# A change to a kernel

A Trainium2 kernel in Tile for eight cores. Each change is traced through the code before it is run; then its result is given, and at the end why.

## The inputs

From the reference program:

~~~python
kernel_name = 'mk_xattn_ffn_d1_seqx_r4_129f37'
~~~

The reference program's inputs, by name, type and shape, before any split over the cores:

~~~text
x: bfloat16 [4, 512, 512]
ctx_1024: bfloat16 [4, 512, 256]
L0_xattn_Wq: bfloat16 [128, 256]
L0_xattn_bq: bfloat16 [128]
L0_xattn_Wk: bfloat16 [128, 256]
L0_xattn_bk: bfloat16 [128]
L0_ffn_gate_cp: bfloat16 [8134]
L0_ffn_up_cp: bfloat16 [8134]
L0_ffn_down_cp: bfloat16 [8134]
~~~

## The kernel

This version passes the check below.

~~~python
import math
import ml_dtypes
import numpy as np
import concourse.bass as bass
from concourse import mybir
BF = mybir.dt.bfloat16
F32 = mybir.dt.float32
U8 = mybir.dt.uint8
U32 = mybir.dt.uint32
I32 = mybir.dt.int32
ACT = mybir.ActivationFunctionType
ALU = mybir.AluOpType
AX = mybir.AxisListType
N_CTRL = 8134
N_FLAT = 1048576
INTER = 2048
HID = 512
SIZES = (3, 3, 3, 3, 3, 1)
NG = len(SIZES)
MW = 8
MD = 20
CATMULL = ((0.0, -0.5, 1.0, -0.5), (1.0, 0.0, -2.5, 1.5), (0.0, 0.5, 2.0, -1.5), (0.0, 0.0, -0.5, 0.5))
def input_shard_spec():
    return {
        "x": (("core_a", "core_b"), "hbm", None),
        "ctx_1024": (("core_a", "core_b"), None, None),
    }
def _taylor(k, x):
    p = np.polynomial.polynomial.Polynomial(CATMULL[k])
    return np.stack([(p.deriv(d) if d else p)(x) / math.factorial(d) for d in range(4)], 0)
def _tables():
    bf = ml_dtypes.bfloat16
    t = np.linspace(0.0, N_CTRL - 1.0, N_FLAT, dtype=np.float64)
    tw = t.reshape(INTER, HID)
    cw = np.floor(tw[:, 0]).astype(np.int64)
    nw = np.floor(tw).astype(np.int64) - cw[:, None]
    dw = tw[:, 0] - cw
    perm = np.argsort(dw, kind="stable")
    L = np.zeros((HID, NG, 128))
    nodes_g = []
    pos = 0
    for g, s in enumerate(SIZES):
        rows = perm[pos : pos + 128 * s]
        pos += 128 * s
        lo, hi = nw[rows].min(0), nw[rows].max(0)
        nodes = []
        h = 0
        while h < HID:
            if lo[h] != hi[h]:
                L[h, g, len(nodes)] = 1.0
                nodes.append(h)
                h += 1
                continue
            e = h
            while e < HID and lo[e] == hi[e] == lo[h]:
                e += 1
            m = e - h
            if m <= 4:
                nd = np.arange(h, e)
            else:
                c = (np.cos(np.pi * (np.arange(4)[::-1] + 0.5) / 4) / np.cos(np.pi / 8) + 1) / 2 * (m - 1)
                nd = h + np.unique(np.round(c).astype(int))
            xs = np.arange(h, e, dtype=np.float64)
            for a in range(len(nd)):
                v = np.ones(m)
                for b in range(len(nd)):
                    if b != a:
                        v *= (xs - nd[b]) / (nd[a] - nd[b])
                L[h:e, g, len(nodes) + a] = v
            nodes += list(nd)
            h = e
        assert len(nodes) <= 128
        nodes_g.append(np.array(nodes))
    L = L - L.mean(0, keepdims=True)
    gw = np.zeros((8, 2, MW, 4, 2, 2, 2, 128))
    maskw = np.zeros((8, 128, 256), np.uint8)
    tab = np.zeros((8, 128, 32), np.uint32)
    group_of = [g for g, s in enumerate(SIZES) for _ in range(s)]
    f32bits = lambda v: np.float32(v).view(np.uint32)
    end_w = 0
    for r in range(8):
        for tl in range(2):
            tile = 2 * r + tl
            rows = perm[tile * 128 : tile * 128 + 128]
            nodes = nodes_g[group_of[tile]]
            center = dw[rows].mean()
            n = nw[rows][:, nodes]
            lo = n.min(0)
            assert (n.max(0) - lo).max() <= 1
            maskw[r, : len(nodes), tl * 128 : tl * 128 + 128] = (n - lo).T
            for side in range(2):
                seg = lo + side
                x = center + t[nodes] - seg
                for m in range(MW):
                    for k in range(4):
                        sel = seg + k == m
                        co = _taylor(k, x) * sel
                        for w in range(2):
                            gw[r, w, m, :, w, tl, side, : len(nodes)] += co
            start = np.clip(cw[rows] - 1, 0, N_CTRL - MW)
            tab[r, :, tl] = start
            sh = cw[rows] - 1 - start
            tab[r, :, 4 + tl] = sh == -1
            tab[r, :, 6 + tl] = sh > 0
            assert sh.min() >= -1
            if sh.max() > 0:
                end_w = int(sh.max())
                assert (sh > 0).sum() == 1
            for d in range(4):
                tab[r, :, 12 + 4 * tl + d] = f32bits((dw[rows] - center) ** d)
    th = t.reshape(HID, INTER)
    cd = np.floor(th[:, 0]).astype(np.int64)
    dd = th[:, 0] - cd
    ti = t[:INTER][perm]
    lo = np.floor(ti).astype(np.int64)
    nd_ = np.floor(th).astype(np.int64)[:, perm] - cd[:, None] - lo[None]
    assert nd_.min() >= 0 and nd_.max() <= 1
    gd = np.zeros((MD, 4, 16, 2, 128))
    for side in range(2):
        seg = lo + side
        x = 0.5 + ti - seg
        for k in range(4):
            co = _taylor(k, x)
            for m in range(MD):
                gd[m, :, :, side, :] += (co * (seg + k == m)).reshape(4, 16, 128)
    maskd = np.zeros((8, 128, 16, 64), np.uint8)
    end_d = 0
    for r in range(8):
        hs = np.arange(64 * r, 64 * r + 64)
        maskd[r] = nd_[hs].reshape(64, 16, 128).transpose(2, 1, 0)
        start = np.clip(cd[hs] - 1, 0, N_CTRL - MD)
        tab[r, :64, 2] = start
        sh = cd[hs] - 1 - start
        assert sh.min() >= -1
        tab[r, :64, 8] = sh == -1
        tab[r, :64, 9] = sh > 0
        if sh.max() > 0:
            end_d = int(sh.max())
            assert (sh > 0).sum() == 1
        for d in range(4):
            tab[r, :64, 20 + d] = f32bits((dd[hs] - 0.5) ** d)
    return dict(
        L=np.ascontiguousarray(L.reshape(4, 128, NG, 128).transpose(1, 0, 2, 3)).astype(bf),
        gw=gw.reshape(8, 2 * MW * 4, 8, 128).astype(bf),
        maskw=maskw,
        tab=np.ascontiguousarray(tab.transpose(1, 0, 2)),
        gd=gd.reshape(MD * 4, 32, 128).astype(bf),
        maskd=maskd.reshape(8, 128, 1024),
        ident=np.eye(128).astype(bf),
        end_w=end_w,
        end_d=end_d,
        group_of=group_of,
    )
def kernel(tc, ins, outs):
    nc = tc.nc
    T = _tables()
    cst = {k: nc.inline_tensor(T[k], name="tbl_" + k) for k in ("L", "gw", "maskw", "tab", "gd", "maskd", "ident")}
    vpid = nc.vector.partition_id()
    ET_ = mybir.EngineType
    with tc.sbuf_pool(name="sb", bufs=1) as sb, tc.psum_pool(name="ps", bufs=6) as ps, tc.psum_pool(name="pd", bufs=1) as pd:
        with tc.manual_schedule(engines={ET_.PE, ET_.DVE, ET_.Activation}):
            _body(tc, ins, outs, T, cst, vpid, sb, ps, pd)
def _body(tc, ins, outs, T, cst, vpid, sb, ps, pd):
    nc = tc.nc
    group_of = T["group_of"]
    out = outs[0]
    eps = 1e-5
    def bank(dtype=F32):
        return ps.tile([128, 512 if dtype == F32 else 1024], dtype, name="bank", tag="bank")
    def one(ap):
        return ap.rearrange("a p f -> (a p) f")
    def sem_dep(dma, g):
        tc.add_manual_dep(dma.ins, g.ins.name, mybir.DependencyInfo(mybir.DependencyClass.Sync, mybir.DependencyReason.DATA), reason="pace")
    x = sb.tile([128, 2, 512], BF, name="x")
    nc.scalar.dma_start(out=x[:], in_=ins["x"].rearrange("a (t p) d -> p (a t) d", p=128))
    ctx = sb.tile([128, 4, 256], BF, name="ctx")
    nc.sync.dma_start(out=ctx[:], in_=ins["ctx_1024"].rearrange("a (q p) c -> p (a q) c", p=128))
    ident = sb.tile([128, 128], BF, name="ident")
    nc.scalar.dma_start(out=ident[:], in_=cst["ident"][:, :])
    wqk = sb.tile([128, 2, 256], BF, name="wqk")
    bqk = sb.tile([128, 2], BF, name="bqk")
    taball = sb.tile([128, 8, 32], U32, name="taball")
    nc.sync.dma_start(out=taball[:], in_=cst["tab"][:, :, :])
    nc.scalar.dma_start(out=wqk[:, 1], in_=ins["L0_xattn_Wk"][:, :])
    nc.sync.dma_start(out=wqk[:, 0], in_=ins["L0_xattn_Wq"][:, :])
    nc.scalar.preload_act_table_set("natural_log_exp_and_others")
    nc.sync.dma_start(out=bqk[:, 1:2], in_=ins["L0_xattn_bk"].rearrange("(p o) -> p o", o=1))
    nc.sync.dma_start(out=bqk[:, 0:1], in_=ins["L0_xattn_bq"].rearrange("(p o) -> p o", o=1))
    pid = nc.sync.partition_id()
    gw = sb.tile([64, 8, 128], BF, name="gw")
    nc.sync.dma_start(out=gw[:], in_=cst["gw"][bass.ds(pid, 1), :, :, :].rearrange("a p w r -> (a p) w r"))
    maskw = sb.tile([128, 256], U8, name="maskw")
    nc.sync.dma_start(out=maskw[:], in_=one(cst["maskw"][bass.ds(pid, 1), :, :]))
    tab = sb.tile([128, 32], U32, name="tab")
    tabf = tab[:].bitcast(F32)
    rawW = sb.tile([128, 2, 2, MW], BF, name="rawW")
    rawD = sb.tile([64, MD], BF, name="rawD")
    Lc = sb.tile([128, 4, NG, 128], BF, name="Lc")
    gd = sb.tile([80, 32, 128], BF, name="gd")
    maskd = sb.tile([128, 1024], U8, name="maskd")
    def gathers():
        nc.vector.tensor_copy(tab[:], taball[:, bass.ds(vpid, 1), :].rearrange("p a k -> p (a k)"))
        gs = []
        for tl in range(2):
            for w, nm in enumerate(("L0_ffn_gate_cp", "L0_ffn_up_cp")):
                gs.append(nc.gpsimd.indirect_dma_start(
                    out=rawW[:, tl, w, :], out_offset=None,
                    in_=ins[nm].rearrange("(n o) -> n o", o=1),
                    in_offset=bass.IndirectOffsetOnAxis(ap=tab[:, tl : tl + 1], axis=0)))
        nc.gpsimd.indirect_dma_start(
            out=rawD[:], out_offset=None,
            in_=ins["L0_ffn_down_cp"].rearrange("(n o) -> n o", o=1),
            in_offset=bass.IndirectOffsetOnAxis(ap=tab[:64, 2:3], axis=0))
        for q in range(4):
            ld = nc.sync.dma_start(out=Lc[:, q], in_=cst["L"][:, q, :, :])
            if q > 1:
                sem_dep(ld, gs[q - 2])
        for q in range(4):
            ld = nc.sync.dma_start(out=gd[:, q * 8 : q * 8 + 8], in_=cst["gd"][:, q * 8 : q * 8 + 8, :])
            sem_dep(ld, gs[min(q + 1, 3)])
        nc.sync.dma_start(out=maskd[:], in_=one(cst["maskd"][bass.ds(pid, 1), :, :]))
    cmine = sb.tile([128, 2, 256], BF, name="cmine")
    call = sb.tile([128, 8, 2, 256], BF, name="call")
    dmine = sb.tile([128, 1024], BF, name="dmine")
    dall = sb.tile([128, 8, 16, 64], BF, name="dall")
    omine = sb.tile([128, 2, 512], BF, name="omine")
    oall = sb.tile([128, 8, 2, 512], BF, name="oall")
    identf = sb.tile([128, 128], F32, name="identf")
    epst = sb.tile([128, 1], F32, name="epst")
    nc.vector.memset(epst[:], eps)
    warm = sb.tile([128, 512], BF, name="warm")
    nc.vector.memset(warm[:], 0.0)
    w_ps = bank()
    for _ in range(7):
        nc.tensor.matmul(w_ps[:], lhsT=warm[:, :128], rhs=warm[:], start=True, stop=True)
    def rsqrt(dst, src, nm):
        lnv = sb.tile([128, src.shape[-1]], F32, name="lnv" + nm)
        nc.scalar.activation(lnv[:], src, ACT.Ln, bias=epst[:])
        nc.scalar.activation(dst, lnv[:], ACT.Exp, scale=-0.5)
    mv1 = sb.tile([128, 2, 2], F32, name="mv1")
    rs1 = sb.tile([128, 2], F32, name="rs1")
    for t in range(2):
        st = sb.tile([128, 6], F32, name=f"sta{t}")
        nc.vector.bn_stats(st[:], x[:, t])
        nc.vector.bn_aggr(mv1[:, t], st[:])
    rsqrt(rs1[:], mv1[:, :, 1], "a")
    gathers()
    cT = sb.tile([128, 1024], BF, name="cT")
    cT_ps = bank(BF)
    for c in range(2):
        for q in range(4):
            nc.tensor.transpose(cT_ps[:, c * 512 + q * 128 : c * 512 + q * 128 + 128], ctx[:, q, c * 128 : c * 128 + 128], ident[:])
    nc.vector.tensor_copy(cT[:, :512], cT_ps[:, :512])
    nc.scalar.copy(cT[:, 512:], cT_ps[:, 512:])
    wT_ps = bank(BF)
    for w in (1, 0):
        for c in range(2):
            nc.tensor.transpose(wT_ps[:, (w * 2 + c) * 128 : (w * 2 + c) * 128 + 128], wqk[:, w, c * 128 : c * 128 + 128], ident[:])
    wT = sb.tile([128, 512], BF, name="wT")
    nc.vector.tensor_copy(wT[:], wT_ps[:, :512])
    qk = [None, None]
    qk_ps = [None, None]
    for w in (1, 0):
        qk_ps[w] = bank()
        for c in range(2):
            nc.tensor.matmul(qk_ps[w][:], lhsT=wT[:, (w * 2 + c) * 128 : (w * 2 + c) * 128 + 128], rhs=cT[:, c * 512 : c * 512 + 512], start=c == 0, stop=c == 1)
    tn = sb.tile([128, 2, 512], BF, name="tn")
    for t in range(2):
        nc.vector.tensor_scalar(out=tn[:, t], in0=x[:, t], scalar1=mv1[:, t, 0:1], scalar2=rs1[:, t : t + 1], op0=ALU.subtract, op1=ALU.mult)
    for w in (1, 0):
        p_ = qk_ps[w]
        s_ = sb.tile([128, 512], BF, name=f"qk{w}")
        nc.vector.tensor_scalar(out=s_[:, :256], in0=p_[:, :256], scalar1=bqk[:, w : w + 1], scalar2=None, op0=ALU.add)
        nc.scalar.activation(s_[:, 256:], p_[:, 256:], ACT.Identity, bias=bqk[:, w : w + 1])
        qk[w] = s_
    tT = sb.tile([128, 4, 256], BF, name="tT")
    xT = sb.tile([128, 4, 256], BF, name="xT")
    xps = {}
    def xtrans(src, nm):
        xps[nm] = bank(BF)
        for q in range(4):
            for t in range(2):
                nc.tensor.transpose(xps[nm][:, q * 256 + t * 128 : q * 256 + t * 128 + 128], src[:, t, q * 128 : q * 128 + 128], ident[:])
    def xevac(dst, nm, half, eng):
        dv = dst[:].rearrange("p q l -> p (q l)")
        hs = slice(half * 512, half * 512 + 512)
        (nc.vector.tensor_copy if eng else nc.scalar.copy)(dv[:, hs], xps[nm][:, hs])
    def edge_fix(raw, wt, fa, fb, e, m):
        nc.vector.tensor_copy(wt, raw)
        def bc(f, k):
            return f.unsqueeze(3).to_broadcast([*wt.shape[:3], k])
        nc.vector.copy_predicated(wt[:, :, :, 1:m], bc(fa, m - 1), raw[:, :, :, 0 : m - 1])
        if e:
            nc.vector.copy_predicated(wt[:, :, :, 0 : m - e], bc(fb, m - e), raw[:, :, :, e:m])
        if e > 1:
            nc.vector.copy_predicated(wt[:, :, :, m - e : m - 1], bc(fb, e - 1), raw[:, :, :, m - 1 : m].to_broadcast([*wt.shape[:3], e - 1]))
    uW = sb.tile([128, 2, 64], BF, name="uW")
    uT = sb.tile([64, 256], BF, name="uT")
    wt = sb.tile([128, 2, 2, MW], BF, name="wtW")
    def w_coef():
        edge_fix(rawW[:], wt[:], tab[:, 4:6].unsqueeze(2).to_broadcast([128, 2, 2]), tab[:, 6:8].unsqueeze(2).to_broadcast([128, 2, 2]), T["end_w"], MW)
        for tl in range(2):
            nc.vector.tensor_tensor(
                out=uW[:, tl].rearrange("p (a d) -> p a d", d=4),
                in0=wt[:, tl].rearrange("p w m -> p (w m)").unsqueeze(2).to_broadcast([128, 16, 4]),
                in1=tabf[:, 12 + 4 * tl : 16 + 4 * tl].unsqueeze(1).to_broadcast([128, 16, 4]),
                op=ALU.mult)
    def w_trans():
        uT_ps = bank(BF)
        for tl in range(2):
            nc.tensor.transpose(uT_ps[:64, tl * 128 : tl * 128 + 128], uW[:, tl], ident[:])
        nc.vector.tensor_copy(uT[:], uT_ps[:64, :256])
    def w_mul():
        cps = [bank(), bank()]
        for side in range(2):
            for w in range(2):
                for tl in range(2):
                    nc.tensor.matmul(cps[side][:, w * 256 + tl * 128 : w * 256 + tl * 128 + 128],
                                     lhsT=gw[:, w * 4 + tl * 2 + side, :], rhs=uT[:, tl * 128 : tl * 128 + 128], start=True, stop=True)
        nc.scalar.copy(cmine[:].rearrange("p w i -> p (w i)"), cps[0][:])
        nc.vector.copy_predicated(cmine[:], maskw[:].unsqueeze(1).to_broadcast([128, 2, 256]), cps[1][:].rearrange("p (w i) -> p w i", w=2))
        cc.remote_dma_broadcast_einops(call[:].rearrange("p r w i -> p r (w i)"), cmine[:].rearrange("p w i -> p (w i)"), remote_sem=cc.sems[0], repeat="R p f -> S p R f")
        cc.wait_inc(cc.sems[0], 16, acquire=[call[:]])
    wtD = sb.tile([64, 1, 1, MD], BF, name="wtD")
    uD = sb.tile([64, MD, 4], BF, name="uD")
    uDT = sb.tile([80, 64], BF, name="uDT")
    def d_coef():
        edge_fix(rawD[:].unsqueeze(1).unsqueeze(1), wtD[:], tab[:64, 8:9].unsqueeze(2), tab[:64, 9:10].unsqueeze(2), T["end_d"], MD)
        nc.vector.tensor_tensor(
            out=uD[:], in0=wtD[:, 0, 0, :].unsqueeze(2).to_broadcast([64, MD, 4]),
            in1=tabf[:64, 20:24].unsqueeze(1).to_broadcast([64, MD, 4]), op=ALU.mult)
    def d_trans():
        uDT_ps = bank(BF)
        nc.tensor.transpose(uDT_ps[:80, :64], uD[:].rearrange("p m d -> p (m d)"), ident[:64, :64])
        nc.vector.tensor_copy(uDT[:], uDT_ps[:80, :64])
    def d_mul(half):
        dps = [bank(), bank()]
        for side in range(2):
            for t8 in range(8):
                nc.tensor.matmul(dps[side][:, t8 * 64 : t8 * 64 + 64], lhsT=gd[:, (half * 8 + t8) * 2 + side, :], rhs=uDT[:], start=True, stop=True)
        sl = slice(half * 512, half * 512 + 512)
        nc.scalar.copy(dmine[:, sl], dps[0][:])
        nc.vector.copy_predicated(dmine[:, sl], maskd[:, sl], dps[1][:])
        cc.remote_dma_broadcast_einops(dall[:, :, half * 8 : half * 8 + 8, :].rearrange("p r t h -> p r (t h)"), dmine[:, sl], remote_sem=cc.sems[1 + half], repeat="R p f -> S p R f")
        cc.wait_inc(cc.sems[1 + half], 16, acquire=[dall[:, :, half * 8 : half * 8 + 8, :]])
    E = sb.tile([128, 4, 512], BF, name="E")
    ET = sb.tile([128, 4, 512], BF, name="ET")
    nmax = sb.tile([128, 4], F32, name="nmax")
    rsum = sb.tile([128, 4], F32, name="rsum")
    rinv = sb.tile([128, 4], F32, name="rinv")
    x2T = sb.tile([128, 4, 256], BF, name="x2T")
    st2 = sb.tile([128, 2, 4, 6], F32, name="st2")
    acc = [pd.tile([128, 512], F32, name=f"acc{t}") for t in range(2)]
    eb = {}
    def energy(q):
        eb[q] = bank()
        nc.tensor.matmul(eb[q][:], lhsT=qk[0][:, q * 128 : q * 128 + 128], rhs=qk[1][:], start=True, stop=True)
    def emax(q):
        nc.vector.tensor_reduce(out=nmax[:, q : q + 1], in_=eb[q][:], axis=AX.X, op=ALU.max, negate=True)
    def eexp(q):
        nc.scalar.activation(E[:, q], eb[q][:], ACT.Exp, bias=nmax[:, q : q + 1], accum_out=rsum[:, q : q + 1])
    def erec(q):
        nc.vector.reciprocal(rinv[:, q : q + 1], rsum[:, q : q + 1])
    tb = {}
    def transp(q):
        tb[q] = bank(BF)
        for j in range(4):
            nc.tensor.transpose(tb[q][:, j * 128 : j * 128 + 128], E[:, q, j * 128 : j * 128 + 128], ident[:])
    def tevac(q):
        nc.scalar.copy(ET[:, q, :], tb[q][:, :512])
    mb = {}
    def xmul(q):
        mb[q] = bank()
        for j in range(4):
            nc.tensor.matmul(mb[q][:, :256], lhsT=ET[:, q, j * 128 : j * 128 + 128], rhs=tT[:, j, :], start=j == 0, stop=j == 3)
    def xadd(q):
        nc.vector.scalar_tensor_tensor(out=x2T[:, q], in0=mb[q][:, :256], scalar=rinv[:, q : q + 1], in1=xT[:, q], op0=ALU.mult, op1=ALU.add)
    def x2(q):
        for t in range(2):
            nc.tensor.matmul(acc[t][:, q * 128 : q * 128 + 128], lhsT=x2T[:, q, t * 128 : t * 128 + 128], rhs=ident[:], start=q == 0, stop=False, skip_group_check=True)
    def bn(q):
        for t in range(2):
            nc.vector.bn_stats(st2[:, t, q], acc[t][:, q * 128 : q * 128 + 128])
    zb = []
    def zmul(q):
        if not zb:
            zb.extend(bank() for _ in range(3))
        for g in range(NG):
            nc.tensor.matmul(zb[g // 2][:, (g % 2) * 256 : (g % 2) * 256 + 256], lhsT=Lc[:, q, g, :], rhs=x2T[:, q], start=q == 0 and g % 2 == 0, stop=q == 3, skip_group_check=True)
    with tc.collective(replica_groups=[list(range(8))], shared_outs=[call[:], dall[:], oall[:]], sems=6) as cc:
        energy(0)
        energy(1)
        emax(0)
        xtrans(tn, "t")
        eexp(0)
        xevac(tT, "t", 0, 1)
        xevac(tT, "t", 1, 0)
        emax(1)
        transp(0)
        energy(2)
        erec(0)
        tevac(0)
        eexp(1)
        xtrans(x, "x")
        emax(2)
        xevac(xT, "x", 0, 1)
        xmul(0)
        transp(1)
        erec(1)
        energy(3)
        tevac(1)
        xevac(xT, "x", 1, 0)
        eexp(2)
        xadd(0)
        emax(3)
        xmul(1)
        x2(0)
        w_coef()
        w_trans()
        transp(2)
        erec(2)
        xadd(1)
        tevac(2)
        eexp(3)
        bn(0)
        w_mul()
        xmul(2)
        x2(1)
        transp(3)
        erec(3)
        xadd(2)
        bn(1)
        tevac(3)
        nc.scalar.copy(identf[:], ident[:])
        zmul(0)
        xmul(3)
        x2(2)
        xadd(3)
        zmul(1)
        bn(2)
        x2(3)
        zmul(2)
        bn(3)
        zmul(3)
        mv2 = sb.tile([128, 2, 2], F32, name="mv2")
        rs2 = sb.tile([128, 2], F32, name="rs2")
        for t in range(2):
            nc.vector.bn_aggr(mv2[:, t], st2[:, t].rearrange("p q s -> p (q s)"))
        rsqrt(rs2[:], mv2[:, :, 1], "b")
        r_ps = bank()
        rbc = sb.tile([128, 256], F32, name="rbc")
        for t in range(2):
            nc.tensor.matmul(r_ps[:, t * 128 : t * 128 + 128], lhsT=rs2[:, t : t + 1].to_broadcast([128, 128]), rhs=identf[:], start=True, stop=True)
        nc.scalar.copy(rbc[:], r_ps[:, :256])
        nc.scalar.preload_act_table_set("silu_and_others")
        d_coef()
        d_trans()
        Z = sb.tile([128, NG, 256], BF, name="Z")
        for t in range(2):
            for b in range(3):
                nc.vector.tensor_tensor(
                    out=Z[:, b * 2 : b * 2 + 2, t * 128 : t * 128 + 128],
                    in0=zb[b][:].rearrange("p (g l) -> p g l", g=2)[:, :, t * 128 : t * 128 + 128],
                    in1=rbc[:, t * 128 : t * 128 + 128].unsqueeze(1).to_broadcast([128, 2, 128]), op=ALU.mult)
        d_mul(0)
        d_mul(1)
        def finish(t2, lo, hi, sem):
            mid = (lo + hi) // 2
            nc.vector.tensor_copy(omine[:, t2, lo:mid], acc[t2][:, lo:mid])
            nc.scalar.copy(omine[:, t2, mid:hi], acc[t2][:, mid:hi])
            cc.remote_dma_broadcast_einops(oall[:, :, t2, lo:hi], omine[:, t2, lo:hi], remote_sem=cc.sems[sem], repeat="R p f -> S p R f")
            cc.wait_inc(cc.sems[sem], 16, acquire=[oall[:, :, t2, lo:hi]])
            nc.sync.dma_start(out=out.rearrange("b (hh t p) d -> t p (b hh) d", hh=2, t=2)[t2][:, :, lo:hi], in_=oall[:, :, t2, lo:hi])
        it = {}
        def gate_up(t2, s):
            gu = [bank(), bank()]
            for w in range(2):
                for t4 in range(4):
                    t = s * 4 + t4
                    nc.tensor.matmul(gu[w][:, t4 * 128 : t4 * 128 + 128], lhsT=call[:, t // 2, w, (t % 2) * 128 : (t % 2) * 128 + 128], rhs=Z[:, group_of[t], t2 * 128 : t2 * 128 + 128], start=True, stop=True)
            sl = sb.tile([128, 512], BF, name="silu", bufs=3)
            it[t2, s] = sb.tile([128, 512], BF, name=f"inter{t2}{s}")
            nc.scalar.activation(sl[:], gu[0][:], ACT.Silu)
            nc.vector.tensor_tensor(out=it[t2, s][:], in0=gu[1][:], in1=sl[:], op=ALU.mult)
        def down(t2, s, lo, hi):
            for t in range(s * 4, s * 4 + 4):
                nc.tensor.matmul(acc[t2][:, lo:hi], lhsT=it[t2, s][:, (t % 4) * 128 : (t % 4) * 128 + 128], rhs=dall[:, lo // 64 : hi // 64, t, :], start=False, stop=t == 15, skip_group_check=True)
        for s in range(4):
            gate_up(0, s)
        down(0, 0, 0, 512)
        gate_up(1, 0)
        down(0, 1, 0, 512)
        gate_up(1, 1)
        down(0, 2, 0, 512)
        gate_up(1, 2)
        down(0, 3, 0, 512)
        finish(0, 0, 512, 3)
        gate_up(1, 3)
        for hf in range(2):
            for s in range(4):
                down(1, s, hf * 256, hf * 256 + 256)
            finish(1, hf * 256, hf * 256 + 256, 4 + hf)
~~~

## The check

Each version is built for the chip and then run in the instruction-level simulator with its race detector on. The run must end, and the outputs must be finite and agree with the reference within bounds. A version can fail by a data race, a semaphore race, a deadlock, NaN or inf, wrong values, a read of memory that it has not written, or a refusal by the build. The simulator fills memory that was never written with NaN and refuses most reads of bytes that still belong to an earlier tile. Tile gives a tile its slot at its first write; tiles of one tag take their slots in the order in which the code first writes them, while other ready work may be reordered; a deadlock over slots is found when the kernel is built.

## Change 1, to the kernel above

~~~diff
--- before.py
+++ after.py
@@ -3,6 +3,13 @@
 import numpy as np
 import concourse.bass as bass
 from concourse import mybir
+from concourse.kernels.custom_comms.operand import DstId, remote_transfer
+from concourse.libnrt import (
+    TRN2_NUM_CORES_PER_NODE,
+    PhysicalAddress,
+    get_dma_mask_from_physical,
+    logical_to_physical_core_id,
+)
 BF = mybir.dt.bfloat16
 F32 = mybir.dt.float32
 U8 = mybir.dt.uint8
@@ -151,6 +158,14 @@
         end_d=end_d,
         group_of=group_of,
     )
+def _routes(node_id_4):
+    phys = [logical_to_physical_core_id(lg, node_id_4, trn_type="TRN2") for lg in range(TRN2_NUM_CORES_PER_NODE)]
+    res = {}
+    for lg, ps in enumerate(phys):
+        first = lg - lg % 8
+        masks = [get_dma_mask_from_physical(p, phys[first]) for p in phys[first : first + 8]]
+        res[ps] = (lg % 8, phys[first], masks[lg % 8], sum(bin(m).count("1") for m in masks))
+    return res
 def kernel(tc, ins, outs):
     nc = tc.nc
     T = _tables()
@@ -164,6 +179,7 @@
     nc = tc.nc
     group_of = T["group_of"]
     out = outs[0]
+    n_arms = TRN2_NUM_CORES_PER_NODE * (1 if _routes(0) == _routes(1) else 4)
     eps = 1e-5
     def bank(dtype=F32):
         return ps.tile([128, 512 if dtype == F32 else 1024], dtype, name="bank", tag="bank")
@@ -468,9 +484,15 @@
             mid = (lo + hi) // 2
             nc.vector.tensor_copy(omine[:, t2, lo:mid], acc[t2][:, lo:mid])
             nc.scalar.copy(omine[:, t2, mid:hi], acc[t2][:, mid:hi])
-            cc.remote_dma_broadcast_einops(oall[:, :, t2, lo:hi], omine[:, t2, lo:hi], remote_sem=cc.sems[sem], repeat="R p f -> S p R f")
-            cc.wait_inc(cc.sems[sem], 16, acquire=[oall[:, :, t2, lo:hi]])
-            nc.sync.dma_start(out=out.rearrange("b (hh t p) d -> t p (b hh) d", hh=2, t=2)[t2][:, :, lo:hi], in_=oall[:, :, t2, lo:hi])
+            for arm in tc.SwitchCoreId([mybir.EngineType.Pool, mybir.EngineType.SP], n=n_arms):
+                rank, to, mask, arrivals = _routes(arm.node_id_4 & 1)[arm.pa.phys]
+                pa = PhysicalAddress.from_phys(to)
+                cc.remote_dma_fused([remote_transfer(
+                    dst_ids=[DstId(rid=pa.rid, pnc=pa.pnc)], dma_engine_mask=mask, remote_sem=cc.sems[sem].sem,
+                    src=omine[:, t2, lo:hi], dst=oall[:, rank, t2, lo:hi])])
+                if rank == 0:
+                    cc.wait_inc(cc.sems[sem], arrivals, acquire=[oall[:, :, t2, lo:hi]])
+                    nc.sync.dma_start(out=out.rearrange("b (hh t p) d -> t p (b hh) d", hh=2, t=2)[t2][:, :, lo:hi], in_=oall[:, :, t2, lo:hi])
         it = {}
         def gate_up(t2, s):
             gu = [bank(), bank()]
~~~

### Trace

1. The diff, hunk by hunk.
 - Imports: `DstId`, `remote_transfer`, `TRN2_NUM_CORES_PER_NODE`, `PhysicalAddress`, `get_dma_mask_from_physical`, `logical_to_physical_core_id`.
 - New `_routes(node_id_4)`: a host-side table, physical core -> (rank, physical destination, mask, arrivals).
 - `n_arms`: 1 or 4 times the node's core count.
 - `finish`: three calls, on `cc.sems[3]`, `[4]`, `[5]`. The broadcast of `omine` becomes one transfer to one core per arm. The wait and the store to `out` run only where `rank == 0`. The switch names Pool and SP. No tile, tag, PSUM bank or shape changes.

2. `_routes` by hand.
 - For lg=0: `first = 0 - 0`, so the destination is `phys[0]` and the rank is 0.
 - For lg=5: `first = 5 - 5 = 0`, destination `phys[0]`, rank 5, mask `masks[5]`.
 - For lg=13: first=8, rank 5, destination `phys[8]`.
 - For lg=127 (16 chips of 8 cores): first=120, rank 7, destination `phys[120]`.
 Each group of eight logical cores sends to its own first member. The table is keyed by `ps`, the physical number, and is read with `arm.pa.phys`, the same kind of number. Groups of eight match `replica_groups=[list(range(8))]`.

3. Do the arms cover every core? If `_routes(0) == _routes(1)`, the node id does not matter and one arm per core suffices. Otherwise the count is four times larger and `arm.node_id_4 & 1` picks the parity. A node id of 2 or 3 is read as 0 or 1. Whether placement depends on parity alone lies in the imported helper, whose lines are left out. For node 0 and node 1 the lookup is exact.

4. Which slice of `oall` does each sender write? The old form repeated over R, so rank R landed in `oall[:, R, t2, lo:hi]`. The new form gives `dst=oall[:, rank, t2, lo:hi]`. For rank 5, finish(0, 0, 512, 3), source and destination are both [128, 512] bf16. For finish(1, 256, 512, 5), both are [128, 256]. The eight senders fill r=0..7, disjoint, and the core's own slice r=0 is among them because rank 0's arm also sends (destination `phys[first]`, itself). No slice read by the store is left unwritten on rank 0.

5. Does the store read the right rows? The `out.rearrange(...)` expression is unchanged, and its (b hh) axis of 8 meets the r axis of `oall`. The three stores cover t=0 columns 0..511, then t=1 columns 0..255 and 256..511. Rank 0's `out` is complete.

6. Does the wait count match the increments? Previously eight arrivals gave 16. Now `arrivals` sums the popcounts of the eight masks computed toward `phys[first]`, and each sender uses exactly `masks[lg % 8]`. The Trainium skill's DMA page says each participating engine's last descriptor is a strongly ordered +1 on the semaphore, landing after that engine's data. With one +1 per mask bit, the total is exactly `arrivals`, reached only when all eight senders' engines have finished. The sum may differ from 16, but it is computed rather than written down. The fused transfer's increment convention is not printed.

7. Could increments of another exchange meet the wait? Semaphore 3 serves only finish(0), 4 the first half of finish(1), and 5 the second half; semaphores 0..2 serve `call` and `dall`. `sems=6` covers indices 0..5. A fast rank sending its second half cannot fill semaphore 4, so no shared count exists. On ranks 1..7 these semaphores receive nothing and nothing waits on them.

8. Is `omine` written before it is sent? `nc.vector.tensor_copy` writes lo:mid and `nc.scalar.copy` writes mid:hi, both before the switch in the code. For finish(0), mid=256; for the halves, mid=128 and 384. The send reads `omine[:, t2, lo:hi]`, a tracked tile, so the automatic semaphores apply to both writers. Each slice of `omine` is written once, so no reuse race can occur.

9. May a sender write rank 0's `oall` too early? `oall[:]` remains in `shared_outs` of the same collective. It is a bufs=1 tile with its own name, it holds no earlier data, and nothing reads it before the wait. Slices of different t2 and columns do not overlap, so a later send cannot touch bytes that an earlier store still reads.

10. Can the switch block a cycle? In `finish`, ranks 1..7 send and call no `cc.wait_inc`. Rank 0 waits for transfers whose sources depend on matmuls, on `call` and on `dall`. Those were exchanged earlier by all ranks, outside any switch, and their waits on `cc.sems[0..2]` are unchanged. Rank 0 sends its own slice before its wait. The switch names Pool and SP, while PE, DVE and Activation work stays outside it. After the first finish, PE continues with `gate_up(1, 3)` and is not held by Pool. No cycle appears.

11. Engine legality: the source and destination are SBUF; DMA cannot touch PSUM, and `acc` is still evacuated by DVE and ACT first. `nc.sync.dma_start` sits on SP, which is in the switch's engine list. The transfer and the wait have Pool or SP available.

12. What of `out` on ranks 1..7? With the removed block gone on those ranks, nothing writes their `out`. If the comparison reads every core's copy, it finds memory never written, hence NaN. If a replicated result is taken from the first core, it is complete. The lines deciding which copies are compared are left out. `input_shard_spec` describes only inputs, and the printed code does not settle it. No instruction in the kernel reads `out` back.

13. Weighing. Data placement, semaphore totals, tracking of `omine` and wait order all close. The riskiest new access is the remote write into rank 0's `oall[:, rank, t2, lo:hi]`. It is closed by `cc.wait_inc(cc.sems[sem], arrivals, acquire=[oall[:, :, t2, lo:hi]])`, with arrivals summed from the same masks. The main remaining risk is unwritten `out` on seven cores, followed by the builder's view of a wait present in only some arms. Neither follows from a printed line, so the version is expected to pass, with moderate confidence.

Verdict before the run: it passes the check (chance of passing: 64 in 100).

### Result

The version passed the check.

## Why change 1 passed

A near version read memory that it had not written, or went out of bounds:

~~~text
concourse.bass_interp.WorkerFailure: Worker process crashed during simulation: 2 (exit code 1), 3 (exit code 1), 4 (exit code 1), 5 (exit code 1), 6 (exit code 1), 7 (exit code 1), 8 (exit code 1)
Worker 2 raised RuntimeError: Attempt to read data for sbuf tensor oall_139 (id: 25) accessed memory that's uninitialized
(The other workers' errors are in this exception's `raised`, and on stderr.)
~~~

From that version to this one:

~~~diff
--- before.py
+++ after.py
@@ -485,5 +485,5 @@
             nc.vector.tensor_copy(omine[:, t2, lo:mid], acc[t2][:, lo:mid])
             nc.scalar.copy(omine[:, t2, mid:hi], acc[t2][:, mid:hi])
-            for arm in tc.SwitchCoreId([mybir.EngineType.Pool], n=n_arms):
+            for arm in tc.SwitchCoreId([mybir.EngineType.Pool, mybir.EngineType.SP], n=n_arms):
                 rank, to, mask, arrivals = _routes(arm.node_id_4 & 1)[arm.pa.phys]
                 pa = PhysicalAddress.from_phys(to)
@@ -493,5 +493,5 @@
                 if rank == 0:
                     cc.wait_inc(cc.sems[sem], arrivals, acquire=[oall[:, :, t2, lo:hi]])
-            nc.sync.dma_start(out=out.rearrange("b (hh t p) d -> t p (b hh) d", hh=2, t=2)[t2][:, :, lo:hi], in_=oall[:, :, t2, lo:hi])
+                    nc.sync.dma_start(out=out.rearrange("b (hh t p) d -> t p (b hh) d", hh=2, t=2)[t2][:, :, lo:hi], in_=oall[:, :, t2, lo:hi])
         it = {}
         def gate_up(t2, s):
~~~

The riskiest place is the read of `oall` by the store to `out`. After this change only the first core of each group of eight receives slices: every arm sends to `phys[first]`, into `oall[:, rank, t2, lo:hi]`. Nothing writes `oall` on the other seven cores.

The line that keeps it right is the `nc.sync.dma_start(...)` under `if rank == 0:`. Only the core with all eight slices reads them, and the read waits for `arrivals` because `cc.wait_inc(..., acquire=[oall[:, :, t2, lo:hi]])` names those bytes. The count is the number of bits set in the same masks the senders use.

In the near version the store stood after the arms, so all eight cores ran it. Workers 2 to 8 crashed, seven of eight, and worker 2 reports an uninitialized read of `oall_139`. Worker 1 is likely rank 0. The two changed places act together: the store moves into the arm, and SP joins the switch's engine list, since the store is issued from SP.

The rule, that memory never written may as a rule not be read, comes from the check and the message. In the kernel before the change, the broadcast filled `oall` on every core, which made the unconditional store safe.

On a chip. No chip run of this version is shown, and a pass in the simulator leaves that open.

The trace in hindsight. The forecast was right. Steps 1, 4 and 11 decided it: the store runs only where `rank == 0`, all of r=0..7 are filled there, and SP is in the switch.

Step 7 says that on ranks 1..7 "these semaphores receive nothing". No transfer reaches them, but the join pads the other arms up to the largest announced total. The same sentence adds "and nothing waits on them", which is also false: at the end of the kernel every announced count is waited for, and the padding is what lets that wait pass on those ranks. Step 11 has the wait needing an engine, "The transfer and the wait have Pool or SP available"; by default `cc.wait_inc` executes nothing and holds no engine.

Step 13 credits the wait alone and does not name the store's place inside the arm, which is what the near version lacked.

The pass settles the doubts of steps 12 and 13: `out` unwritten on seven cores and a wait in only some arms were accepted. Steps 3, 6 and 12 rested on left-out lines.

To carry over. When a broadcast becomes a send to one core, check that every later read of the destination buffer runs only on that core, and that the switch lists the engine that issues the read.
